# A change to a kernel

A Trainium2 kernel in raw Bass. Each change is traced through the code before it is run; then its result is given, and at the end why.

## The inputs

The reference program's inputs, by name, type and shape:

~~~text
x: float32 [3327, 128]
adj: float32 [3327, 3327]
L0_gnn_gcn_w: float32 [128, 128]
L0_gnn_gcn_b: float32 [128]
L0_gnn_ln_g: float32 [128]
L0_gnn_ln_b: float32 [128]
L0_gnn_w_in: float32 [128, 512]
L0_gnn_conv_w: float32 [256, 4]
L0_gnn_conv_b: float32 [256]
L0_gnn_w_xp: float32 [256, 40]
L0_gnn_w_dt: float32 [8, 256]
L0_gnn_b_dt: float32 [256]
L0_gnn_A_log: float32 [256, 16]
L0_gnn_D_skip: float32 [256]
L0_gnn_w_out: float32 [256, 128]
L1_gnn_W: float32 [128, 128]
L2_gnn_gat_W: float32 [3, 128, 128]
L2_gnn_gat_a: float32 [3, 256, 1]
L2_gnn_edge_Wih: float32 [384, 128]
L2_gnn_edge_Whh: float32 [384, 128]
L2_gnn_edge_bih: float32 [384]
L2_gnn_edge_bhh: float32 [384]
L2_gnn_node_Wih: float32 [384, 128]
L2_gnn_node_Whh: float32 [384, 128]
L2_gnn_node_bih: float32 [384]
L2_gnn_node_bhh: float32 [384]
L3_gnn_W1: float32 [64, 128]
L3_gnn_W2: float32 [64, 64]
L3_gnn_W3: float32 [64, 128]
L3_gnn_U1: float32 [2, 128, 128]
L3_gnn_U2: float32 [2, 128, 128]
L3_gnn_ln_g: float32 [128]
L3_gnn_ln_b: float32 [128]
~~~

## The kernel

This version passes the check below. Parts that the changes do not touch are left out, as marked.

~~~python
# ... lines 1 to 3 stand in the diff
F32 = mybir.dt.float32
BF16 = mybir.dt.bfloat16
I32 = mybir.dt.int32
ACT = mybir.ActivationFunctionType
ALU = mybir.AluOpType
AX = mybir.AxisListType.X
ds = bass.ds
N = 3327
P = 128
T = (N + P - 1) // P
NP = T * P
CW = 416
NCH = NP // CW
PW = 2 * P
NPC = NP // PW
BANK = 512
GROUPS = [(g, min(4, T - 4 * g)) for g in range((T + 3) // 4)]
DI = 256
DS = 16
DR = 8
HEADS = 3
# ... lines 25 to 31 stand in the diff
    def __init__(self, nc, name, ctx):
        self.nc, self.name, self.ctx, self.all, self.block = nc, name, ctx, [], None
    def sb(self, what, shape, dt=F32):
        return self.ctx.enter_context(self.nc.sbuf_tensor(f"{self.name}_{what}", shape, dt))
    def ps(self, what, shape, dt=F32):
        return self.ctx.enter_context(self.nc.psum_tensor(f"{self.name}_{what}", shape, dt))
    def sem(self, what):
        self.all.append(self.nc.alloc_semaphore(name=f"{self.name}_{what}"))
        return self.all[-1]
    def sems(self, what, n):
        return [self.sem(f"{what}{b}") for b in range(n)]
class Counter:
    def __init__(self, eng, sem):
        self.eng, self.sem, self.base, self.n, self.outer = eng, sem, 0, 0, []
    def __call__(self, op):
        op.then_inc(self.sem, 1)
        self.n += 1
        self.eng.wait_ge(self.sem, self.base + self.n)
    @contextmanager
    def loop(self, rounds, per):
        with self.eng.Fori(0, rounds) as i:
            self.outer.append((self.base, self.n))
            self.base, self.n = self.base + self.n + i * per, 0
            yield i
            assert self.n == per, f"a round counts {self.n}, not {per}"
        base, n = self.outer.pop()
        self.base, self.n = base, n + rounds * per
def signal(eng, op, sem, value):
    op.then_inc(sem, 1)
    eng.wait_ge(sem, value + 1)
def opens(eng, *sems):
    for s in sems:
        for one in s if isinstance(s, (list, tuple)) else (s,):
            eng.sem_inc(one, 1)
def apart(eng):
    eng.nop(nofuse=True)
# ... lines 68 to 70 left out
        st = Stage(nc, name, ctx)
# ... lines 72 to 75 left out
def pairs(eng, count, body):
    with eng.Fori(0, count // 2) as i:
        body(i, 0)
        body(i, 1)
    if count % 2:
        body(count // 2, 0)
def layer_norm(nc, k, name, src, dst, relu, scale=None, shift=None):
    with stage(nc, name) as st:
        mean, var = st.ps("mean", [P, 2, BANK]), st.ps("var", [P, 2, BANK])
        xc, sq, sd, rs = (st.sb(w, [P, 2, CW]) for w in ("xc", "sq", "sd", "rs"))
        s_mean, s_xc, s_sq, s_var, s_sd, s_out = (st.sems(w, 2) for w in ("mean", "xc", "sq", "var", "sd", "out"))
        s_v = st.sem("v")
# ... lines 88 to 90 left out
        def _(pe):
            opens(pe, s_mean, s_var)
            with pe.Fori(0, NCH // 2) as i:
                for b in range(2):
                    pe.wait_ge(s_xc[b], i + 1)
                    pe.matmul(mean[:, b, :CW], k.avg[:], src[:, cols(i, b)], start=True, stop=True).then_inc(s_mean[b], 1)
                for b in range(2):
                    pe.wait_ge(s_sq[b], i + 2)
                    pe.wait_ge(s_sd[b], i + 1)
                    pe.matmul(var[:, b, :CW], k.avg[:], sq[:, b, :], start=True, stop=True).then_inc(s_var[b], 1)
        @st.block.vector
        def _(v):
            opens(v, s_xc, s_out)
            own = Counter(v, s_v)
            per = 2 if relu else 6
# ... lines 106 to 131 left out
def by_tiles(nc, name, emit, place, width=P, scale=None):
    with stage(nc, name) as st:
        ps = st.ps("ps", [P, len(GROUPS), BANK])
        s_full, s_out = st.sems("full", len(GROUPS)), st.sems("out", 2)
        @st.block.tensor
        def _(pe):
            opens(pe, s_full)
            for g, n in GROUPS:
                for q in range(n):
                    op = emit(pe, ps[:, g, q * width:(q + 1) * width], 4 * g + q)
                op.then_inc(s_full[g], 1)
        def copies(eng, who):
            opens(eng, s_out[who])
            count = 0
            for g, n in GROUPS:
                if g % 2 != who:
                    continue
                eng.wait_ge(s_full[g], 2)
# ... lines 150 to 158 left out
            eng.wait_ge(s_out[who], count + 1)
# ... lines 160 to 168 left out
def rows_times(nc, k, name, src, w, dst, scale=None):
    by_tiles(nc, name, lambda pe, out, t: pe.matmul(out, src[:, t * P:(t + 1) * P], w, start=True, stop=True),
             rows_of(dst), scale=scale)
def spread(nc, k, name, vec, dst):
    with stage(nc, name) as st:
        diag = st.sb("diag", [P, T, P])
        ps = st.ps("ps", [P, len(GROUPS), BANK])
        s_diag, s_full, s_out = st.sem("diag"), st.sem("full"), st.sem("out")
        @st.block.vector
        def _(v):
            opens(v, s_diag)
            for t in range(T):
                v.tensor_scalar(diag[:, t, :], k.ident[:], vec[:, t:t + 1], None, ALU.mult).then_inc(s_diag, 1)
        @st.block.tensor
        def _(pe):
            opens(pe, s_full)
            for g, n in GROUPS:
                pe.wait_ge(s_diag, 4 * g + n + 1)
                pe.matmul(ps[:, g, 0:n * P], k.ones[:], diag[:, 4 * g:4 * g + n, :], start=True, stop=True).then_inc(s_full, 1)
        @st.block.scalar
        def _(a):
            opens(a, s_out)
            for g, n in GROUPS:
                a.wait_ge(s_full, g + 2)
                a.activation(rows_of(dst)(g, n), ps[:, g, 0:n * P], ACT.Copy).then_inc(s_out, 1)
            a.wait_ge(s_out, len(GROUPS) + 1)
# ... lines 195 to 201 left out
def vec_columns():
    at, found = 0, {}
    for name, n in VECS:
        found[name] = at
        at += n
    return found, at
VCOL, NVEC = vec_columns()
def setup(nc, k, d):
    with stage(nc, "setup") as st:
# ... lines 211 to 213 left out
        ps = st.ps("ps", [P, 7, BANK])
        small = st.ps("small", [P, 2 * HEADS])
        s_c, s_x, s_w, s_v, s_m = st.sem("const"), st.sem("x"), st.sem("w"), st.sem("vec"), st.sem("m")
        s_t, s_copy, s_wa, s_own, s_a = st.sem("t"), st.sem("copy"), st.sem("wa"), st.sem("own"), st.sem("act")
# ... lines 218 to 220 left out
        def _(sp):
# ... lines 222 to 225 left out
            sp.dma_start(xr[0:N - full * P, full, :], x[full * P:N, :]).then_inc(s_x, 16)
# ... lines 227 to 275 left out
        def _(v):
# ... lines 277 to 287 left out
            for g, n in GROUPS:
                v.wait_ge(s_t, g + 2)
                own(v.tensor_copy(k.XT[:, 4 * g * P:(4 * g + n) * P], ps[:, g, 0:n * P]))
                v.sem_inc(s_copy, 1)
            for g in range((NW + 3) // 4):
                n = min(4, NW - 4 * g)
                v.wait_ge(s_t, 7 + g + 2)
                for q in range(n):
                    j = 4 * g + q
                    rows, width = (DA if j == AT_W2 else P), (DA if j >= AT_W1 else P)
# ... lines 298 to 302 left out
        def _(pe):
# ... lines 304 to 306 left out
            for g, n in GROUPS:
                for q in range(n):
                    op = pe.transpose(ps[:, g, q * P:(q + 1) * P], xr[:, 4 * g + q, :], k.ident[:])
                op.then_inc(s_t, 1)
            pe.wait_ge(s_w, 16 * (len(WEIGHTS) + 4) + 1)
            for g in range((NW + 3) // 4):
                pe.wait_ge(s_copy, g + 2)
                for q in range(min(4, NW - 4 * g)):
                    j = 4 * g + q
                    rows, width = (DA if j >= AT_W1 else P), (DA if j == AT_W2 else P)
                    op = pe.transpose(ps[0:width, g, q * P:q * P + rows], wr[0:rows, j, 0:width], k.ident[0:rows, 0:rows])
                op.then_inc(s_t, 1)
# ... lines 319 to 322 left out
def adjacency_and_gcn(nc, k, adj, adjT):
    with stage(nc, "gcn") as st:
        row = st.sb("row", [P, 2, NP])
        AT = st.sb("AT", [P, 2, T, PW])
        junk = st.sb("junk", [P, NP], BF16)
        pick = st.sb("pick", [P, P])
        ps, acc = st.ps("ps", [P, 7, BANK]), st.ps("acc", [P, 2, PW])
        s_pad, s_own = st.sem("pad"), st.sem("own")
        s_row, s_deg, s_min = st.sems("row", 2), st.sems("deg", 2), st.sems("min", 2)
        s_tr, s_ev = st.sems("tr", 7), st.sems("ev", 7)
        s_acc, s_agg, s_diag, s_store = st.sems("acc", 2), st.sems("agg", 2), st.sems("diag", 2), st.sems("store", 2)
        @st.block.sync
        def _(sp):
            opens(sp, s_row)
            sp.wait_ge(s_pad, 2)
            def body(i, b):
                c = 2 * i + b
                for r in range(2):
                    sp.wait_ge(s_tr[6], 2 * c + r + 1)
# ... lines 342 to 345 left out
                    if isinstance(c, int) and c == NPC - 1 and r == 1:
                        n = N - (T - 1) * P
                        sp.dma_start(row[0:n, r, 0:N], adj[(T - 1) * P:N, :]).then_inc(s_row[r], 16)
                    else:
                        sp.dma_start(row[:, r, 0:N], adj[ds((2 * c + r) * P, P), :]).then_inc(s_row[r], 16)
            pairs(sp, NPC, body)
        @st.block.gpsimd
        def _(g):
            opens(g, s_pad)
            g.memset(row[:, :, N:NP], 0.0).then_inc(s_pad, 1)
        @st.block.tensor
        def _(pe):
            opens(pe, s_tr, s_acc)
            def body(i, b):
# ... lines 360 to 384 left out
        def _(v):
            opens(v, s_min, s_diag, s_ev[0::2])
            own = Counter(v, s_own)
            def body(i, b):
# ... lines 389 to 395 left out
                for r in range(2):
                    block = AT[:, b, ds(2 * c + r, 1), r * P:(r + 1) * P].rearrange("p o w -> p (o w)")
                    own(v.scalar_tensor_tensor(pick[:], block, 1.0, k.ident[:], ALU.mult, ALU.mult,
                                               accum_out=k.dn[:, ds(2 * c + r, 1)]))
# ... lines 400 to 405 left out
        def _(a):
            opens(a, s_deg, s_agg, s_store, s_ev[1::2])
            def body(i, b):
# ... lines 409 to 416 left out
                signal(a, a.activation(k.OT[:, ds(c * PW, PW)], acc[:, b, :], ACT.Relu,
                                       bias=k.vec[:, VCOL["L0_gnn_gcn_b"]:VCOL["L0_gnn_gcn_b"] + 1]), s_agg[b], i + 1)
# ... lines 419 to 423 left out
def inspect_adjacency(nc, k):
    with stage(nc, "inspect") as st:
        root, low, rowlow = st.sb("root", [P, T]), st.sb("low", [P, 1]), st.sb("rowlow", [1, 1])
        ps = st.ps("ps", [1, P])
        s_deg, s_root, s_low, s_t, s_own = st.sem("deg"), st.sem("root"), st.sem("low"), st.sem("t"), st.sem("own")
# ... lines 429 to 441 left out
        def _(a):
            opens(a, s_root)
            a.wait_ge(s_deg, 2)
            signal(a, a.activation(root[:], k.deg[:], ACT.Sqrt), s_root, 1)
        @st.block.tensor
        def _(pe):
            opens(pe, s_t)
            pe.wait_ge(s_low, 2)
            pe.transpose(ps[:], low[:], k.ident[:]).then_inc(s_t, 1)
def mamba_inputs(nc, k):
    with stage(nc, "min") as st:
# ... lines 453 to 460 left out
        s_own, s_act = st.sem("own"), st.sem("act")
# ... lines 462 to 545 left out
def mamba_scan(nc, k):
    with stage(nc, "scan") as st:
        dA, dB, H = (st.sb(w, [P, 2, 2, CW]) for w in ("dA", "dB", "H"))
        last = st.sb("last", [P, DS, 2])
# ... lines 550 to 553 left out
        s_bb, s_cc, s_dA, s_scan, s_dB, s_hc, s_y = (st.sems(w, 2) for w in ("bb", "cc", "dA", "scan", "dB", "hc", "y"))
        s_yz, s_wo, s_xt, s_own = st.sem("yz"), st.sem("wo"), st.sem("xt"), st.sem("own")
# ... lines 556 to 558 left out
        def _(pe):
            opens(pe, s_bb, s_cc, s_y, s_wo)
            with pe.Fori(0, NCH) as i:
# ... lines 562 to 569 left out
                for n in range(DS):
# ... lines 571 to 577 left out
                    op.then_inc(s_y[n % 2], 1)
# ... lines 579 to 584 left out
        def _(a):
            opens(a, s_dA)
            with a.Fori(0, NCH) as i:
                cols = ds(i * CW, CW)
                for n in range(DS):
                    b, u = n % 2, i * HALF + n // 2
                    a.wait_ge(s_scan[b], u + 1)
                    apart(a)
                    a.activation(dA[:, b, 0, :], k.DT[:, 0, cols], ACT.Exp, scale=k.alog[:, 0, n:n + 1]).then_inc(s_dA[b], 1)
                    a.activation(dA[:, b, 1, :], k.DT[:, 1, cols], ACT.Exp, scale=k.alog[:, 1, n:n + 1]).then_inc(s_dA[b], 1)
        @st.block.vector
        def _(v):
# ... lines 597 to 599 left out
            with own.loop(NCH, 2 * DS + 2) as i:
                cols = ds(i * CW, CW)
                for n in range(DS):
# ... lines 603 to 610 left out
                    v.wait_ge(s_y[b], u + 1)
                    signal(v, v.tensor_tensor(HC[:, b], H[:, b], cc[:, b:b + 1, :CW].to_broadcast([P, 2, CW]), ALU.mult), s_hc[b], u + 1)
                for b in range(2):
                    v.wait_ge(s_y[b], (i + 1) * HALF + 1)
# ... lines 615 to 620 left out
def adjacency_pass(nc, k, name, adjT, finish, per, signs=None):
    with stage(nc, name) as st:
        AT = st.sb("AT", [P, 2, T, PW])
        acc = st.ps("acc", [P, 2, BANK])
        if signs:
            mask = st.sb("mask", [P, 2, T, PW], BF16)
            sacc = st.ps("sacc", [18, 2, BANK])
            s_mask, s_sacc, s_sout = st.sems("mask", 2), st.sems("sacc", 2), st.sems("sout", 2)
        s_load, s_clear, s_acc, s_out = st.sems("load", 2), st.sems("clear", 2), st.sems("acc", 2), st.sems("out", 2)
        s_own = st.sem("own")
        @st.block.sync
        def _(sp):
            opens(sp, s_load)
            def body(i, b):
                sp.wait_ge(s_acc[b], i + 1)
                if signs:
                    apart(sp)
                    sp.wait_ge(s_mask[0], 2 * i + b + 1)
                    sp.wait_ge(s_mask[1], 2 * i + b + 1)
                sp.dma_start(AT[:, b], adjT[ds(2 * i + b, 1)].rearrange("o p t w -> p (o t) w")).then_inc(s_load[b], 16)
            pairs(sp, NPC, body)
        @st.block.tensor
        def _(pe):
            opens(pe, s_acc, *([s_sacc] if signs else []))
            def body(i, b):
# ... lines 646 to 653 left out
                op.then_inc(s_acc[b], 1)
# ... lines 655 to 663 left out
        def _(v):
            opens(v, s_clear, s_out, *([s_mask] if signs else []))
            own = Counter(v, s_own)
            def body(i, b):
# ... lines 668 to 676 left out
                v.wait_ge(s_acc[b], i + 2)
# ... lines 678 to 685 left out
        if signs:
            @st.block.scalar
            def _(a):
                opens(a, s_sout)
                def body(i, b):
                    c = 2 * i + b
                    for s in range(2):
                        a.wait_ge(s_sacc[s], c + 2)
                        signal(a, a.activation(signs[s][:, ds(c * PW, PW)], sacc[:, s, :PW], ACT.Copy), s_sout[s], c + 1)
                pairs(a, NPC, body)
def gru(nc, k, name, sup, w, bi, bh, weight):
    with stage(nc, name) as st:
        ps = st.ps("ps", [P, 2, 4, BANK])
        rg, zg, nt, ng, o = (st.sb(x, [P, 2, CW]) for x in ("r", "z", "nt", "ng", "o"))
        s_ps, s_rz, s_nt, s_n, s_out = (st.sems(x, 2) for x in ("ps", "rz", "nt", "n", "out"))
        s_own = st.sem("own")
# ... lines 702 to 745 left out
def split_gat_vectors(nc, k, V):
    with stage(nc, "split") as st:
        rest = st.sb("rest", [P, T, 6])
        s_own = st.sem("own")
        @st.block.vector
        def _(v):
            own = Counter(v, s_own)
            for part in range(3):
                own(v.tensor_copy(k.V3[:, :, 6 * part:6 * part + 6], V[:]))
                own(v.tensor_tensor(rest[:], V[:], k.V3[:, :, 6 * part:6 * part + 6], ALU.subtract))
                own(v.tensor_copy(V[:], rest[:]))
def attention_logits(nc, k, h, Gp, Gm, E):
    with stage(nc, f"elog{h}") as st:
        ps = st.ps("ps", [P, 2, 2, BANK])
        s_ps, s_out = st.sems("ps", 2), st.sems("out", 2)
        @st.block.tensor
        def _(pe):
            opens(pe, s_ps)
            with pe.Fori(0, NCH // 2) as i:
                for b in range(2):
                    cols = ds((2 * i + b) * CW, CW)
                    pe.wait_ge(s_out[b], 2 * i + 1)
                    for s, (x, y) in enumerate(((Gp, Gm), (Gm, Gp))):
                        pe.matmul(ps[:, b, s, :CW], k.gsel[:, 2 * h, :], x[:, cols], start=True, stop=False)
                        op = pe.matmul(ps[:, b, s, :CW], k.gsel[:, 2 * h + 1, :], y[:, cols], start=False, stop=True)
                    op.then_inc(s_ps[b], 1)
        @st.block.vector
        def _(v):
            opens(v, s_out)
            own = Counter(v, st.sem("own"))
            with own.loop(NCH // 2, 4) as i:
                for b in range(2):
                    cols = ds((2 * i + b) * CW, CW)
                    v.wait_ge(s_ps[b], i + 2)
                    for s in range(2):
                        own(v.tensor_scalar(E[:, s, cols], ps[:, b, s, :CW], 0.2, None, ALU.mult))
                        signal(v, v.tensor_tensor(E[:, s, cols], E[:, s, cols], ps[:, b, s, :CW], ALU.max), s_out[b], 2 * i + s + 1)
def attention_head(nc, k, h, adj, E, SUP):
    with stage(nc, f"head{h}") as st:
# ... lines 785 to 787 left out
        ps, acc = st.ps("ps", [P, 7, BANK]), st.ps("acc", [P, P])
        s_pad, s_own = st.sem("pad"), st.sem("own")
        s_row, s_L, s_P, s_PA = (st.sems(w, 2) for w in ("row", "L", "P", "PA"))
        s_tr, s_ev = st.sems("tr", 7), st.sem("ev")
        s_acc, s_sup = st.sem("acc"), st.sem("sup")
        HT2 = T // 2
        @st.block.gpsimd
        def _(g):
            opens(g, s_pad)
            g.memset(row[:, :, N:NP], 0.0).then_inc(s_pad, 1)
        @st.block.sync
        def _(sp):
            opens(sp, s_row)
            sp.wait_ge(s_pad, 2)
            def body(i):
                for b in range(2):
                    sp.wait_ge(s_PA[b], i + 1)
                    if isinstance(i, int) and b == 1:
                        n = N - (T - 1) * P
                        sp.dma_start(row[0:n, b, 0:N], adj[(T - 1) * P:N, :]).then_inc(s_row[b], 16)
                    else:
                        sp.dma_start(row[:, b, 0:N], adj[ds((2 * i + b) * P, P), :]).then_inc(s_row[b], 16)
            with sp.Fori(0, HT2 - 1) as i:
                body(i)
            body(HT2 - 1)
        @st.block.vector
        def _(v):
# ... lines 815 to 817 left out
            with own.loop(HT2, 8) as i:
                for b in range(2):
# ... lines 820 to 824 left out
                    v.wait_ge(s_tr[6], 2 * i + 1)
# ... lines 826 to 839 left out
                for b in range(2):
# ... lines 841 to 843 left out
                    v.wait_ge(s_acc, 2 * i + b + 2)
# ... lines 845 to 851 left out
        def _(a):
            opens(a, s_P, s_ev)
            with a.Fori(0, HT2) as i:
                def exps(b):
                    a.wait_ge(s_L[b], i + 2)
                    signal(a, a.activation(L[:, b, :], L[:, b, :], ACT.Exp, bias=ml[:, b:b + 1], accum_out=rs[:, b, 0:1]), s_P[b], i + 1)
                exps(0)
                exps(1)
                for b in range(2):
                    a.wait_ge(s_acc, 2 * i + b + 1)
                    for g, n in GROUPS:
                        a.wait_ge(s_tr[g], 2 * i + b + 2)
                        signal(a, a.activation(PT[:, 4 * g:4 * g + n, :], ps[:, g, 0:n * P].rearrange("p (t w) -> p t w", w=P), ACT.Copy),
                               s_ev, (2 * i + b) * 7 + g + 1)
        @st.block.tensor
        def _(pe):
            opens(pe, s_tr, s_acc)
            with pe.Fori(0, HT2) as i:
                for b in range(2):
                    pe.wait_ge(s_PA[b], i + 2)
                    pe.wait_ge(s_ev, (2 * i + b) * 7 + 1)
                    for g, n in GROUPS:
                        for q in range(n):
                            j = 4 * g + q
                            op = pe.transpose(ps[:, g, q * P:(q + 1) * P], L[:, b, j * P:(j + 1) * P], k.ident[:])
                        op.then_inc(s_tr[g], 1)
                    pe.wait_ge(s_sup, 2 * i + b + 1)
                    pe.wait_ge(s_ev, (2 * i + b + 1) * 7 + 1)
                    for j in range(T):
                        op = pe.matmul(acc[:], k.SW[:, j, :], PT[:, j, :], start=j == 0, stop=j == T - 1)
                    op.then_inc(s_acc, 1)
def queries_and_keys(nc, k, name, src, QT, KT):
    with stage(nc, name) as st:
        ps = st.ps("ps", [P, 3, BANK])
        q1 = st.sb("q1", [DA, CW])
        s_a, s_q1, s_q, s_copy = st.sem("a"), st.sem("q1"), st.sem("q"), st.sem("copy")
        @st.block.tensor
        def _(pe):
            opens(pe, s_a, s_q)
            with pe.Fori(0, NCH) as i:
                cols = ds(i * CW, CW)
                pe.wait_ge(s_copy, 2 * i + 1)
                pe.matmul(ps[0:DA, 0, :CW], k.wt[:, AT_W1, 0:DA], src[:, cols], start=True, stop=True)
                pe.matmul(ps[0:DA, 1, :CW], k.wt[:, AT_W3, 0:DA], src[:, cols], start=True, stop=True).then_inc(s_a, 1)
                pe.wait_ge(s_q1, i + 2)
                apart(pe)
                pe.matmul(ps[0:DA, 2, :CW], k.wt[0:DA, AT_W2, 0:DA], q1[:], start=True, stop=True).then_inc(s_q, 1)
        @st.block.scalar
        def _(a):
            opens(a, s_q1, s_copy)
            with a.Fori(0, NCH) as i:
                cols = ds(i * CW, CW)
                a.wait_ge(s_a, i + 2)
                signal(a, a.activation(q1[:], ps[0:DA, 0, :CW], ACT.Copy), s_q1, i + 1)
                signal(a, a.activation(KT[:, cols], ps[0:DA, 1, :CW], ACT.Copy), s_copy, 2 * i + 1)
# ... lines 907 to 1003 stand in the diff
        s_ps, s_out = st.sems("ps", 2), st.sems("out", 2)
        @st.block.tensor
        def _(pe):
            opens(pe, s_ps)
            with pe.Fori(0, NCH // 2) as i:
                for b in range(2):
                    pe.wait_ge(s_out[b], i + 1)
                    for n, (w, x) in enumerate(terms):
                        op = pe.matmul(ps[:, b, :CW], w, x[:, ds((2 * i + b) * CW, CW)], start=n == 0, stop=n == len(terms) - 1)
                    op.then_inc(s_ps[b], 1)
        @st.block.vector
        def _(v):
            opens(v, s_out)
            with v.Fori(0, NCH // 2) as i:
                for b in range(2):
                    cols = ds((2 * i + b) * CW, CW)
                    v.wait_ge(s_ps[b], i + 2)
                    signal(v, v.tensor_tensor(Z[:, cols], first[:, cols], ps[:, b, :CW], ALU.add), s_out[b], i + 1)
def program(nc, d, out, probes=()):
    adjT = nc.dram_tensor("adjT", (NPC, P, T, PW), F32).ap()
    probes = dict(probes)
    def probe(name, buf):
        if name in probes:
            with stage(nc, "probe_" + name) as st:
                s = st.sem("s")
                @st.block.sync
                def _(sp):
                    opens(sp, s)
                    sp.dma_start(probes[name], buf[:]).then_inc(s, 16)
                    sp.wait_ge(s, 17)
    with ExitStack() as ctx:
        def sb(name, shape, dt=F32):
            return ctx.enter_context(nc.sbuf_tensor(name, shape, dt))
        k = Kept()
        k.XT, k.HT, k.OT = sb("XT", [P, NP]), sb("HT", [P, NP]), sb("OT", [P, NP])
        k.ident, k.nident, k.avg, k.ones = (sb(n, [P, P]) for n in ("ident", "nident", "avg", "ones"))
        k.eps, k.vec, k.wt, k.gatw = sb("eps", [P, 1]), sb("vec", [P, NVEC]), sb("wt", [P, NW, P]), sb("gatw", [P, HEADS, P])
        k.wa, k.gsel = sb("wa", [P, 2 * HEADS]), sb("gsel", [18, 6, P])
        k.deg, k.rdeg, k.dinv, k.dn, k.least = (sb(n, [P, T]) for n in ("deg", "rdeg", "dinv", "dn", "least"))
        k.negative = sb("negative", [1, 1], I32)
        with ExitStack() as early:
# ... lines 1045 to 1052 left out
            with nc.sbuf_tensor("SW0", [P, T, P], F32) as k.SW:
# ... lines 1054 to 1068 left out
        with nc.sbuf_tensor("DB", [P, NP], F32) as DB:
# ... lines 1070 to 1076 left out
        with nc.sbuf_tensor("Gp", [18, NP], F32) as Gp, nc.sbuf_tensor("Gm", [18, NP], F32) as Gm:
            with nc.sbuf_tensor("V", [P, T, 6], F32) as V, nc.sbuf_tensor("V3", [P, T, 18], BF16) as k.V3:
# ... lines 1079 to 1084 left out
            with nc.sbuf_tensor("DNB", [P, NP], F32) as DNB:
                spread(nc, k, "spread2", k.dn, DNB)
                gru(nc, k, "gru1", k.OT, AT_EDGE, VCOL["L2_gnn_edge_bih"], VCOL["L2_gnn_edge_bhh"], DNB)
            with nc.sbuf_tensor("E2", [P, 2, NP], F32) as E2:
# ... lines 1089 to 1092 left out
        with nc.sbuf_tensor("DNB2", [P, NP], F32) as DNB:
# ... lines 1094 to 1099 left out
        with nc.sbuf_tensor("ZT", [P, NP], F32) as ZT, nc.sbuf_tensor("Xa", [P, T, P], F32) as Xa:
            src = k.HT
            for n in range(2):
                with nc.sbuf_tensor(f"QT{n}", [DA, NP], F32) as QT, nc.sbuf_tensor(f"KT{n}", [DA, NP], F32) as KT:
# ... lines 1104 to 1109 left out
                with nc.sbuf_tensor(f"RB{n}", [P, NP], F32) as RB:
# ... lines 1111 to 1113 left out
                if n == 0:
                    to_rows(nc, k, "xfrows", k.OT, k.SW)
                    with nc.sbuf_tensor("XaT", [P, NP], F32) as XaT:
# ... lines 1117 to 1119 left out
                else:
                    with nc.sbuf_tensor("XbT", [P, NP], F32) as XbT:
# ... lines 1122 to 1126 left out
def copy_all(nc, k, name, src, dst, scale=1.0):
    with stage(nc, name) as st:
        s = st.sem("s")
# ... lines 1130 to 1132 left out
def finish(nc, k, out):
    with stage(nc, "add") as st:
        s = st.sem("s")
        st.block.vector(lambda v: (opens(v, s), signal(v, v.tensor_tensor(k.XT[:], k.XT[:], k.HT[:], ALU.add), s, 1)))
    to_rows(nc, k, "outrows", k.XT, k.SW)
    with stage(nc, "store") as st:
        s = st.sem("s")
        full = N // P
        @st.block.sync
        def _(sp):
            opens(sp, s)
            sp.dma_start(out[0:full * P, :].rearrange("(t p) d -> p t d", p=P), k.SW[:, 0:full, :]).then_inc(s, 16)
            sp.dma_start(out[full * P:N, :], k.SW[0:N - full * P, full, :]).then_inc(s, 16)
            sp.wait_ge(s, 33)
# ... lines 1147 to 1165 left out
~~~

## The check

Each version is built for the chip and then run in the instruction-level simulator with its race detector on. The run must end, and the outputs must be finite and agree with the reference within bounds. A version can fail by a data race, a semaphore race, a deadlock, NaN or inf, wrong values, a read of memory that it has not written, or a refusal by the build. The simulator fills memory that was never written with NaN and refuses most reads of bytes that still belong to an earlier tile.

## Change 1, to the kernel above

~~~diff
--- before.py
+++ after.py
@@ -1,3 +1,4 @@
+import math
 from contextlib import ExitStack, contextmanager
 import concourse.bass as bass
 from concourse import mybir
@@ -25,7 +26,6 @@
 DA = 64
 MASKED = -9e15
 TOP_P = 0.9
-SEARCH = 24
 class Kept:
     pass
 class Stage:
@@ -907,97 +907,278 @@
                 a.wait_ge(s_q, i + 2)
                 signal(a, a.activation(QT[:, cols], ps[0:DA, 2, :CW], ACT.Copy), s_copy, 2 * i + 2)
 def top_p_attention(nc, k, name, QT, KT, X, Y):
-    LOWEST = -10.43
-    WIDTH = 10.5
+    LOWEST, HIGHEST = -10.43, 0.07
+    ROUNDS, BISECTIONS = 6, 40
+    Q = T // 2
+    E = W = None
     with stage(nc, name) as st:
-        Z, E = st.sb("Z", [P, 2, NP]), st.sb("E", [P, 2, NP])
+        E, W = st.sb("E", [P, 2, 2, NP]), k.OT
         PT, qs, junk = st.sb("PT", [P, T, P]), st.sb("qs", [DA, 2, P]), st.sb("junk", [P, NP], BF16)
-        mx, nmx, S, lo, cand, mass, step, goal, rm, ge = (
-            st.sb(w, [P, 2]) for w in ("mx", "nmx", "S", "lo", "cand", "mass", "step", "goal", "rm", "ge"))
-        lg, ps, acc = st.ps("lg", [P, 4, BANK]), st.ps("ps", [P, 3, BANK]), st.ps("acc", [P, P])
-        s_q, s_lg, s_z, s_max, s_E, s_A = (st.sems(w, n) for w, n in (("q", 2), ("lg", 4), ("z", 4), ("max", 2), ("E", 2), ("A", 2)))
-        s_tr, s_ev, s_acc, s_y, s_own = st.sem("tr"), st.sem("ev"), st.sem("acc"), st.sem("y"), st.sem("own")
-        H2 = T // 2
-        @st.block.tensor
-        def _(pe):
-            opens(pe, s_lg, s_tr, s_acc)
-            with pe.Fori(0, H2) as i:
-                for b in range(2):
-                    pe.wait_ge(s_q[b], i + 2)
+        part = st.sb("part", [P, 2, 2, NCH])
+        mx, nmx, mu, S, lnS, goal, rS, r4, rm = (st.sb(w, [P, 2, 2]) for w in ("mx", "nmx", "mu", "S", "lnS", "goal", "rS", "r4", "rm"))
+        t, d = st.sb("t", [P, 2, 2]), st.sb("d", [P, 2, 2])
+        F, f, gain, mid, away, far, width, hit, dd, dt, s2, sg = (
+            st.sb(w, [P, 2]) for w in ("F", "f", "gain", "mid", "away", "far", "width", "hit", "dd", "dt", "s2", "sg"))
+        bracket, side = st.sb("bracket", [P, 2, 2]), st.sb("side", [P, 2, 2], I32)
+        e, half, tau, extra = st.sb("e", [P, 2]), st.sb("half", [P, 2]), st.sb("tau", [P, 2]), st.sb("extra", [P, 2])
+        below, above, thr, open_ = (st.sb(w, [P, 2]) for w in ("below", "above", "thr", "open"))
+        top, cum, keep = st.sb("top", [P, 2, 8]), st.sb("cum", [P, 2, 8]), st.sb("keep", [P, 2, 8])
+        one8, count, some = st.sb("one8", [P, 8]), st.sb("count", [1, 1]), st.sb("some", [1, 1], I32)
+        lg, ps, acc, flag = st.ps("lg", [P, 3, BANK]), st.ps("ps", [P, 3, BANK]), st.ps("acc", [P, P]), st.ps("flag", [1, 2])
+        s_q, s_lg, s_z, s_max, s_E, s_lnS, s_A, s_tr, s_ev, s_acc, s_y = (
+            st.sem(w) for w in ("q", "lg", "z", "max", "E", "lnS", "A", "tr", "ev", "acc", "y"))
+        s_t, s_tau, s_extra, s_s2, s_sg, s_open, s_flag, s_own, s_pool, s_rare = (
+            st.sem(w) for w in ("t", "tau", "extra", "s2", "sg", "open", "flag", "own", "pool", "rare"))
+        def over_pairs(eng, body, own=None, per=0):
+            body(0, 0)
+            with (own.loop(Q // 2 - 1, 2 * per) if own else eng.Fori(0, Q // 2 - 1)) as i:
+                body(2 * i + 1, 1)
+                body(2 * i + 2, 0)
+            body(Q - 2, (Q - 2) % 2)
+            body(Q - 1, (Q - 1) % 2)
+        def is_last(p):
+            return isinstance(p, int) and p == Q - 1
+        def is_first(p):
+            return isinstance(p, int) and p == 0
+        @st.block.tensor
+        def _(pe):
+            opens(pe, s_lg, s_tr, s_acc, s_flag)
+            def logits(p):
+                for q in range(2):
+                    pe.wait_ge(s_q, 2 * p + q + 2)
                     for j in range(NCH):
-                        m = j % 4
-                        pe.wait_ge(s_z[m], 2 * (2 * i + b) + j // 4 + 1)
-                        pe.matmul(lg[:, m, :CW], qs[:, b, :], KT[:, j * CW:(j + 1) * CW], start=True, stop=True).then_inc(s_lg[m], 1)
-                for b in range(2):
-                    u = 2 * i + b
-                    pe.wait_ge(s_A[b], i + 2)
+                        n = NCH * (2 * p + q) + j
+                        pe.wait_ge(s_z, max(n - 2, 0) + 1 if isinstance(n, int) else n - 1)
+                        pe.matmul(lg[:, j % 3, :CW], qs[:, q, :], KT[:, j * CW:(j + 1) * CW], start=True, stop=True).then_inc(s_lg, 1)
+            def products(p, b):
+                for q in range(2):
+                    u = 2 * p + q
+                    pe.wait_ge(s_A, u + 2)
                     for g, n in GROUPS:
                         pe.wait_ge(s_ev, 7 * u + max(0, g - 2) + 1)
-                        for q in range(n):
-                            j = 4 * g + q
-                            op = pe.transpose(ps[:, g % 3, q * P:(q + 1) * P], E[:, b, j * P:(j + 1) * P], k.ident[:])
+                        for r in range(n):
+                            j = 4 * g + r
+                            op = pe.transpose(ps[:, g % 3, r * P:(r + 1) * P], E[:, b, q, j * P:(j + 1) * P], k.ident[:])
                         op.then_inc(s_tr, 1)
                     pe.wait_ge(s_y, u + 1)
                     pe.wait_ge(s_ev, 7 * (u + 1) + 1)
                     for j in range(T):
                         op = pe.matmul(acc[:], PT[:, j, :], X[:, j, :], start=j == 0, stop=j == T - 1)
                     op.then_inc(s_acc, 1)
+            def body(p, b):
+                if not is_first(p):
+                    products(p - 1, 1 - b)
+                if not is_last(p):
+                    logits(p + 1)
+                pe.wait_ge(s_open, p + 2)
+                apart(pe)
+                pe.matmul(flag[:], k.ones[:, 0:1], open_[:], start=True, stop=True).then_inc(s_flag, 1)
+            logits(0)
+            over_pairs(pe, body)
+            products(Q - 1, (Q - 1) % 2)
         @st.block.scalar
         def _(a):
-            opens(a, s_q, s_z, s_E, s_ev, s_y)
-            with a.Fori(0, H2) as i:
-                for b in range(2):
-                    u = 2 * i + b
-                    a.wait_ge(s_lg[3], 4 * i + 1)
-                    signal(a, a.activation(qs[:, b, :], QT[:, ds(u * P, P)], ACT.Copy), s_q[b], i + 1)
-                    a.wait_ge(s_A[b], i + 1)
+            opens(a, s_q, s_z, s_E, s_lnS, s_ev, s_y)
+            def exponentials(p, b):
+                for q in range(2):
+                    u = 2 * p + q
+                    a.wait_ge(s_lg, (NCH * (u - 1) if not isinstance(u, int) or u > 1 else 0) + 1)
+                    signal(a, a.activation(qs[:, q, :], QT[:, ds(u * P, P)], ACT.Copy), s_q, u + 1)
+                if not isinstance(p, int) or p > 1:
+                    a.wait_ge(s_tr, 14 * (p - 1) + 1)
+                for q in range(2):
+                    u = 2 * p + q
                     for j in range(NCH):
-                        m = j % 4
-                        a.wait_ge(s_lg[m], 2 * u + j // 4 + 2)
-                        signal(a, a.activation(Z[:, b, j * CW:(j + 1) * CW], lg[:, m, :CW], ACT.Copy), s_z[m], 2 * u + j // 4 + 1)
-                    a.wait_ge(s_max[b], i + 2)
-                    a.wait_ge(s_tr, 14 * i + 1)
-                    signal(a, a.activation(E[:, b, 0:N], Z[:, b, 0:N], ACT.Exp, bias=nmx[:, b:b + 1], accum_out=S[:, b:b + 1]), s_E[b], i + 1)
-                for b in range(2):
-                    u = 2 * i + b
+                        a.wait_ge(s_lg, NCH * u + j + 2)
+                        n = min(CW, N - j * CW)
+                        signal(a, a.activation(E[:, b, q, j * CW:j * CW + n], lg[:, j % 3, :n], ACT.Copy,
+                                               accum_out=part[:, b, q, j:j + 1]), s_z, NCH * u + j + 1)
+                for q in range(2):
+                    a.wait_ge(s_max, 2 * p + q + 2)
+                    signal(a, a.activation(E[:, b, q, 0:N], E[:, b, q, 0:N], ACT.Exp, bias=nmx[:, b, q:q + 1],
+                                           accum_out=S[:, b, q:q + 1]), s_E, 2 * p + q + 1)
+                signal(a, a.activation(lnS[:, b, :], S[:, b, :], ACT.Ln), s_lnS, p + 1)
+            def results(p, b):
+                for q in range(2):
+                    u = 2 * p + q
                     a.wait_ge(s_acc, u + 1)
                     for g, n in GROUPS:
                         a.wait_ge(s_tr, 7 * u + g + 2)
                         signal(a, a.activation(PT[:, 4 * g:4 * g + n, :], ps[:, g % 3, 0:n * P].rearrange("p (t w) -> p t w", w=P), ACT.Copy),
                                s_ev, 7 * u + g + 1)
                     a.wait_ge(s_acc, u + 2)
-                    signal(a, a.activation(Y[:, ds(u, 1), :].rearrange("p o w -> p (o w)"), acc[:], ACT.Copy, scale=rm[:, b:b + 1]), s_y, u + 1)
+                    signal(a, a.activation(Y[:, ds(u, 1), :].rearrange("p o w -> p (o w)"), acc[:], ACT.Copy, scale=rm[:, b, q:q + 1]), s_y, u + 1)
+            def body(p, b):
+                if not is_first(p):
+                    results(p - 1, 1 - b)
+                if not is_last(p):
+                    exponentials(p + 1, 1 - b)
+            exponentials(0, 0)
+            over_pairs(a, body)
+            results(Q - 1, (Q - 1) % 2)
+        @st.block.gpsimd
+        def _(g):
+            opens(g, s_tau, s_extra, s_sg)
+            own = Counter(g, s_pool)
+            own(g.memset(e[:], 2.718281828459045))
+            own(g.memset(half[:], 0.5))
+            def spread_of(p):
+                g.wait_ge(s_s2, p + 2)
+                signal(g, g.tensor_tensor(sg[:], s2[:], half[:], ALU.pow), s_sg, p + 1)
+            def body(p, b):
+                for r in range(ROUNDS + 1):
+                    n = (ROUNDS + 1) * p + r + 1
+                    g.wait_ge(s_t, n + 1)
+                    apart(g)
+                    x = t[:, r % 2, :] if r < ROUNDS else bracket[:, 1, :]
+                    signal(g, g.tensor_tensor(tau[:], e[:], x, ALU.pow), s_tau, n)
+                    if r < ROUNDS - 1:
+                        if r:
+                            own(g.tensor_tensor(dt[:], t[:, r % 2, :], t[:, 1 - r % 2, :], ALU.subtract))
+                        signal(g, g.tensor_tensor(extra[:], tau[:], r4[:, b, :], ALU.mult), s_extra, (ROUNDS - 1) * p + r + 1)
+                if not is_last(p):
+                    spread_of(p + 1)
+            spread_of(0)
+            over_pairs(g, body, own, ROUNDS - 2)
         @st.block.vector
         def _(v):
-            opens(v, s_max, s_A)
+            opens(v, s_max, s_A, s_t, s_s2, s_open)
             own = Counter(v, s_own)
-            own(v.memset(E[:, :, N:NP], 0.0))
-            with own.loop(H2, 2 + 3 + 7 * SEARCH + 4) as i:
-                for b in range(2):
-                    for m in range(4):
-                        v.wait_ge(s_z[m], 2 * (2 * i + b) + 3)
-                    own(v.tensor_reduce(mx[:, b:b + 1], Z[:, b, 0:N], AX, ALU.max))
-                    signal(v, v.tensor_scalar(nmx[:, b:b + 1], mx[:, b:b + 1], -1.0, None, ALU.mult), s_max[b], i + 1)
-                for b in range(2):
-                    v.wait_ge(s_E[b], i + 2)
-                own(v.tensor_scalar(goal[:], S[:], TOP_P, None, ALU.mult))
-                own(v.tensor_scalar(lo[:], mx[:], LOWEST, None, ALU.add))
-                own(v.memset(step[:], WIDTH / 2))
+            own(v.memset(E[:, :, :, N:NP], 0.0))
+            own(v.memset(W[:, N:NP], 0.0))
+            own(v.memset(one8[:], 1.0))
+            def maxima(p, b):
+                for q in range(2):
+                    v.wait_ge(s_z, NCH * (2 * p + q + 1) + 1)
+                    own(v.tensor_reduce(mx[:, b, q:q + 1], E[:, b, q, 0:N], AX, ALU.max))
+                    signal(v, v.tensor_scalar(nmx[:, b, q:q + 1], mx[:, b, q:q + 1], -1.0, None, ALU.mult), s_max, 2 * p + q + 1)
+                own(v.tensor_reduce(mu[:, b, :], part[:, b], AX, ALU.add))
+                own(v.scalar_tensor_tensor(mu[:, b, :], mu[:, b, :], 1.0 / N, nmx[:, b, :], ALU.mult, ALU.add))
+            def first_guess(p, b):
+                v.wait_ge(s_E, 2 * p + 3)
+                v.wait_ge(s_lnS, p + 2)
+                own(v.reciprocal(rS[:, b, :], S[:, b, :]))
+                own(v.tensor_scalar(r4[:, b, :], rS[:, b, :], 4.0, None, ALU.mult))
+                own(v.tensor_scalar(goal[:, b, :], S[:, b, :], TOP_P, None, ALU.mult))
+                own(v.tensor_tensor(s2[:], lnS[:, b, :], mu[:, b, :], ALU.subtract))
+                signal(v, v.tensor_scalar(s2[:], s2[:], -math.log(N), 0.005, ALU.add, ALU.max), s_s2, p + 1)
+                own(v.scalar_tensor_tensor(f[:], s2[:], 2.0, mu[:, b, :], ALU.mult, ALU.add))
+                own(v.memset(bracket[:, 0, :], LOWEST))
+                own(v.memset(bracket[:, 1, :], HIGHEST))
+                v.wait_ge(s_sg, p + 2)
+                own(v.tensor_scalar(gain[:], sg[:], math.sqrt(2) / 0.1755, None, ALU.mult))
+                own(v.scalar_tensor_tensor(f[:], sg[:], -1.28 * math.sqrt(2), f[:], ALU.mult, ALU.add))
+                signal(v, v.tensor_scalar(t[:, 0, :], f[:], -10.2, -0.01, ALU.max, ALU.min), s_t, (ROUNDS + 1) * p + 1)
+            def search_round(p, b, r):
+                n = (ROUNDS + 1) * p + r + 1
+                now, last = r % 2, 1 - r % 2
+                v.wait_ge(s_tau, n + 1)
+                for q in range(2):
+                    own(v.scalar_tensor_tensor(junk[:, 0:N], E[:, b, q, 0:N], tau[:, q:q + 1], E[:, b, q, 0:N],
+                                               ALU.is_ge, ALU.mult, accum_out=F[:, q:q + 1]))
+                own(v.tensor_tensor(f[:], F[:], rS[:, b, :], ALU.mult))
+                own(v.tensor_scalar(side[:, 0, :], f[:], TOP_P, None, ALU.is_ge))
+                own(v.tensor_scalar(side[:, 1, :], f[:], TOP_P, None, ALU.is_lt))
+                for end in range(2):
+                    apart(v)
+                    op = v.copy_predicated(bracket[:, end, :], side[:, end, :], t[:, now, :])
+                    if r < ROUNDS - 1 or end == 0:
+                        own(op)
+                    else:
+                        signal(v, op, s_t, n + 1)
+                if r == ROUNDS - 1:
+                    return
+                v.wait_ge(s_extra, (ROUNDS - 1) * p + r + 2)
+                own(v.scalar_tensor_tensor(d[:, now, :], extra[:], -TOP_P, f[:], ALU.add, ALU.add))
+                if r:
+                    own(v.tensor_tensor(dd[:], d[:, now, :], d[:, last, :], ALU.subtract))
+                    own(v.scalar_tensor_tensor(dd[:], dd[:], -1.0, dd[:], ALU.mult, ALU.max))
+                    own(v.tensor_scalar(dd[:], dd[:], 1e-9, None, ALU.max))
+                    own(v.reciprocal(dd[:], dd[:]))
+                    own(v.scalar_tensor_tensor(far[:], dt[:], -1.0, dt[:], ALU.mult, ALU.max))
+                    own(v.tensor_tensor(far[:], far[:], dd[:], ALU.mult))
+                    own(v.scalar_tensor_tensor(far[:], gain[:], 1.0 / 3.0, far[:], ALU.mult, ALU.max))
+                    own(v.scalar_tensor_tensor(gain[:], gain[:], 3.0, far[:], ALU.mult, ALU.min))
+                own(v.tensor_tensor(far[:], d[:, now, :], gain[:], ALU.mult))
+                own(v.tensor_tensor(far[:], far[:], t[:, now, :], ALU.add))
+                own(v.tensor_tensor(mid[:], bracket[:, 0, :], bracket[:, 1, :], ALU.add))
+                own(v.tensor_tensor(width[:], bracket[:, 1, :], bracket[:, 0, :], ALU.subtract))
+                own(v.scalar_tensor_tensor(mid[:], mid[:], 0.5, far[:], ALU.mult, ALU.subtract))
+                own(v.scalar_tensor_tensor(away[:], mid[:], -1.0, mid[:], ALU.mult, ALU.max))
+                own(v.scalar_tensor_tensor(hit[:], away[:], 2.0, width[:], ALU.mult, ALU.is_ge))
+                own(v.tensor_tensor(mid[:], mid[:], hit[:], ALU.mult))
+                signal(v, v.tensor_tensor(t[:, last, :], far[:], mid[:], ALU.add), s_t, n + 1)
+            def bisect(b):
+                n = 0
+                v.sem_clear(s_rare)
+                for op in (lambda: v.memset(thr[:], 0.0), lambda: v.memset(width[:], 0.5)):
+                    op().then_inc(s_rare, 1)
+                v.wait_ge(s_rare, 2)
+                with v.Fori(0, BISECTIONS):
+                    v.sem_clear(s_rare)
+                    v.tensor_tensor(tau[:], thr[:], width[:], ALU.add).then_inc(s_rare, 1)
+                    v.wait_ge(s_rare, 1)
+                    for q in range(2):
+                        v.scalar_tensor_tensor(junk[:, 0:N], E[:, b, q, 0:N], tau[:, q:q + 1], E[:, b, q, 0:N],
+                                               ALU.is_ge, ALU.mult, accum_out=F[:, q:q + 1]).then_inc(s_rare, 1)
+                        v.wait_ge(s_rare, 2 + q)
+                    v.tensor_tensor(hit[:], F[:], goal[:, b, :], ALU.is_ge).then_inc(s_rare, 1)
+                    v.wait_ge(s_rare, 4)
+                    v.tensor_tensor(hit[:], hit[:], width[:], ALU.mult).then_inc(s_rare, 1)
+                    v.wait_ge(s_rare, 5)
+                    v.tensor_tensor(thr[:], thr[:], hit[:], ALU.add).then_inc(s_rare, 1)
+                    v.wait_ge(s_rare, 6)
+                    v.tensor_scalar(width[:], width[:], 0.5, None, ALU.mult).then_inc(s_rare, 1)
+                    v.wait_ge(s_rare, 7)
+            def threshold(p, b):
+                v.wait_ge(s_tau, (ROUNDS + 1) * (p + 1) + 1)
+                for q in range(2):
+                    own(v.scalar_tensor_tensor(W[:, 0:N], E[:, b, q, 0:N], tau[:, q:q + 1], E[:, b, q, 0:N],
+                                               ALU.is_lt, ALU.mult, accum_out=below[:, q:q + 1]))
+                    apart(v)
+                    own(v.max(top[:, q, :], W[:]))
+                own(v.tensor_tensor(above[:], S[:, b, :], below[:], ALU.subtract))
+                for q in range(2):
+                    own(v.tensor_tensor_scan(cum[:, q, :], one8[:], top[:, q, :], above[:, q:q + 1], ALU.mult, ALU.add))
+                own(v.tensor_tensor(open_[:], cum[:, :, 7], goal[:, b, :], ALU.is_lt))
+                own(v.tensor_tensor(hit[:], above[:], goal[:, b, :], ALU.is_ge))
+                signal(v, v.tensor_tensor(open_[:], open_[:], hit[:], ALU.add), s_open, p + 1)
+                own(v.tensor_tensor(cum[:], cum[:], top[:], ALU.subtract))
+                for q in range(2):
+                    own(v.tensor_scalar(keep[:, q, :], cum[:, q, :], goal[:, b, q:q + 1], 2.0, ALU.is_ge, ALU.mult))
+                own(v.tensor_tensor(keep[:], keep[:], top[:], ALU.add))
+                own(v.tensor_reduce(thr[:], keep[:], AX, ALU.min))
+                v.wait_ge(s_flag, p + 2)
                 apart(v)
-                with own.loop(SEARCH, 7):
-                    own(v.tensor_tensor(cand[:], lo[:], step[:], ALU.add))
-                    for b in range(2):
-                        own(v.scalar_tensor_tensor(junk[:, 0:N], Z[:, b, 0:N], cand[:, b:b + 1], E[:, b, 0:N],
-                                                   ALU.is_ge, ALU.mult, accum_out=mass[:, b:b + 1]))
-                    own(v.tensor_tensor(ge[:], mass[:], goal[:], ALU.is_ge))
-                    own(v.tensor_tensor(ge[:], ge[:], step[:], ALU.mult))
-                    own(v.tensor_tensor(lo[:], lo[:], ge[:], ALU.add))
-                    own(v.tensor_scalar(step[:], step[:], 0.5, None, ALU.mult))
-                for b in range(2):
-                    own(v.scalar_tensor_tensor(E[:, b, 0:N], Z[:, b, 0:N], lo[:, b:b + 1], E[:, b, 0:N],
-                                               ALU.is_ge, ALU.mult, accum_out=mass[:, b:b + 1]))
-                    own(v.tensor_scalar(mass[:, b:b + 1], mass[:, b:b + 1], 1e-12, None, ALU.max))
-                    signal(v, v.reciprocal(rm[:, b:b + 1], mass[:, b:b + 1]), s_A[b], i + 1)
+                own(v.tensor_reduce(count[:], flag[:], AX, ALU.add))
+                own(v.tensor_scalar(some[:], count[:], 0.5, None, ALU.is_ge))
+                apart(v)
+                found = v.value_load(some[0:1, 0:1])
+                with v.If(found != 0):
+                    bisect(b)
+                for q in range(2):
+                    own(v.scalar_tensor_tensor(E[:, b, q, 0:N], E[:, b, q, 0:N], thr[:, q:q + 1], E[:, b, q, 0:N],
+                                               ALU.is_ge, ALU.mult, accum_out=F[:, q:q + 1]))
+                    own(v.tensor_scalar(F[:, q:q + 1], F[:, q:q + 1], 1e-12, None, ALU.max))
+                    signal(v, v.reciprocal(rm[:, b, q:q + 1], F[:, q:q + 1]), s_A, 2 * p + q + 1)
+            def body(p, b):
+                for r in range(ROUNDS):
+                    search_round(p, b, r)
+                    if r == 3 and not is_last(p):
+                        maxima(p + 1, 1 - b)
+                threshold(p, b)
+                if not is_last(p):
+                    first_guess(p + 1, 1 - b)
+            maxima(0, 0)
+            first_guess(0, 0)
+            start = own.n
+            body(0, 0)
+            per = own.n - start
+            with own.loop(Q // 2 - 1, 2 * per) as i:
+                body(2 * i + 1, 1)
+                body(2 * i + 2, 0)
+            body(Q - 2, (Q - 2) % 2)
+            body(Q - 1, (Q - 1) % 2)
 def add_products(nc, k, name, terms, Z, first):
     with stage(nc, name) as st:
         ps = st.ps("ps", [P, 2, BANK])
~~~

### Trace

1. The hunks in order.
 - An import of `math`; `SEARCH` goes.
 - `top_p_attention` is replaced. Its SBUF: `E` [P,2,2,NP], `W = k.OT`, `part` and many [P,2]-sized tiles. Its PSUM: `lg` with 3 banks (was 4), `ps` with 3, `acc` [P,P] and a new `flag` [1,2].
 - Semaphore lists become single counters: `s_q`, `s_lg`, `s_z`, `s_max`, `s_E`, `s_A`. New ones are `s_lnS`, `s_t`, `s_tau`, `s_extra`, `s_s2`, `s_sg`, `s_open`, `s_flag`, `s_pool` and `s_rare`.
 - Tensor block: `logits`, `products`, flag matmul. Scalar block: `exponentials`, `results`. A GpSimd block with `pow`. Vector block: search rounds, `threshold`, conditional `bisect`.

2. Constants. T = 3454 // 128 = 26, NP = 3328, NCH = 8, Q = 13, and GROUPS has 7 entries, the last with n = 2. `over_pairs` runs p = 0, then five rounds giving 1..10, then 11 with slot 1 and 12 with slot 0. All 13 pairs appear once and slots alternate.

3. Space. Old `Z` plus `E` were 2·2·13312 = 53248 bytes per partition; the new `E` is 53248. `PT`, `qs` and `junk` stay. The small tiles add under 1 KiB, so growth is small and the total is not formed.

4. Search handshake, Vector against GpSimd. `s_t` opens at 1. `first_guess` adds one with value 7p+1, rounds 0..4 add one with value n+1 = 7p+r+2, and round 5 adds one with value 7p+7. That is 7 per pair. GpSimd waits n+1 with n = 7p+r+1. For p = 0, r = 0 it waits 2, which `first_guess` supplies; at r = 6 it waits 8, which round 5 supplies. `s_tau` is signalled with value n, and `threshold` waits 7(p+1)+1 = 8. These agree.

5. Can `t` be overwritten while GpSimd still reads it for `dt`? In round r Vector writes `t[:, last, :]` after `v.wait_ge(s_extra, (ROUNDS - 1) * p + r + 2)`. GpSimd completes `dt` through `own(...)` before it signals `s_extra`. Rounds 1..4 give 4 counts, matching `own, ROUNDS - 2`. `s_s2` and `s_sg` pair at p+2. `sg` is rewritten only after the next `s_s2`, by which time its Vector readers have completed. No fault there.

6. Query buffer. `exponentials` rewrites `qs[:, q, :]` for u after `s_lg` reaches 8(u-1)+1, so the 8 matmuls of u-2 have ended (u = 2: value 9). Order holds.

7. Logit banks. Tensor writes `lg[:, j % 3, :CW]` and waits `max(n - 2, 0) + 1 if isinstance(n, int) else n - 1`, with n = 8u + j. Scalar reads `lg[:, j % 3, :n]` and increments `s_z` once per chunk, the counter opening at 1.
 - n = 3 (u = 0, j = 3): bank 0, wait 2, so one copy (index 0) is done. Bank 0 was last used by index 0. Correct.
 - n = 7: bank 1, wait 6, five copies (0..4) done. Bank 1 was last used by index 4. Correct.

8. What happens where u changes, since 8 is not a multiple of 3 and the bank follows j, not n? For u = 0, j = 6 uses bank 0 and j = 7 uses bank 1. Then n = 8 (u = 1, j = 0) uses bank 0 again. Its wait is 7, so six copies (indices 0..5) are done. Bank 0's last user is index 6, whose copy needs `s_z` at 8. The wait is one short. For n = 9 (j = 1, bank 1) the wait is 8, so copies 0..6 are done, yet bank 1 holds index 7. Short by one again. n = 10 (j = 2, bank 2) has predecessor index 5 and is covered.

9. Does another wait order n = 8 after copy 6? `pe.wait_ge(s_q, 2 * p + q + 2)` with p = 0, q = 1 asks for 3. Scalar writes both `qs` copies at the head of `exponentials`, before any chunk copy, so 3 is reached early. Nothing else stands between n = 7 and n = 8 on the tensor queue. Scalar's copy 6 waits `s_lg` >= 8, met by matmul index 6 itself, and so does not exclude matmul 8. Matmul 8 may thus write bank 0 while copy 6 reads it, or before. Tensor order among matmuls does not order it against a Scalar read. By the Trainium skill's PSUM page, a TensorE write and a ScalarE access in one bank and quadrant at once is a collision with wrong reads. Here even the bytes are the same.

10. Middle and last pairs. In the loop n is symbolic and the wait is n-1, the same value. At p = 6, q = 1, n = 104 goes to bank 0, waits 103, and so covers copies 0..101; bank 0 was used by index 102. At p = 12, q = 1, n = 200 waits 199, covering 0..197, while index 198 is in bank 0. For q = 0 the shortfall in the count is the same, but `s_q` for u = 2p comes after the preceding pair's copies in Scalar order, and each `signal` waits for completion, so that boundary is covered. The q = 1 boundary has no such cover, in every pair.

11. Could a cycle stop the run before? Tensor does `logits(0)`; Scalar copies; Vector `maxima(0)` waits `s_z` 9 and 17; Scalar's `Exp` waits `s_max` 2 and 3; `first_guess(0)` waits `s_E` 3 and `s_lnS` 2. In body 0 Tensor runs `logits(1)` and then waits `s_open` 2, while Vector's round 3 runs `maxima(1)`, whose copies Scalar makes. `threshold(0)` raises `s_open`, and the flag matmul follows. No cycle, and the boundary of step 8 is met within `logits(0)`.

12. The remaining places. `E` slot reuse waits `s_tr` at 14(p-1)+1, covering pair p-2. `flag` is read before `s_A` is raised. `acc` and `flag` are smaller than a bank, and `results(p-1)` can read `acc` while the flag matmul writes; whether they share a bank depends on the allocator and stays open. In `bisect`, `s_rare` is incremented, cleared and waited on only by Vector, each clear after the final wait. `W = k.OT` depends on left-out lines 1104 to 1126 for whether `k.OT` is live, so nothing is concluded.

13. Weighing. The missing order in steps 8 to 10 is in the printed counts for every pair and is met first, in pair 0, between the tensor write of `lg` bank 0 for chunk 8 and the Scalar read for chunk 6. The possible shared bank of `acc` and `flag` and the use of `k.OT` rank below it. The forecast is a data race in PSUM.

Verdict before the run: it fails with a data race (chance of passing: 4 in 100).

### Result

The version failed with a data race.

~~~text
PsumBankConflict: PSUM bank conflict (core 0): Activation READ(topp0_lg) and the earlier PE WRITE(topp0_lg) both use PSUM bank 0, partitions 0-31, and nothing orders them: the earlier instruction is PE instruction #7617 and engine Activation is only synchronized with PE instructions through #7615.
Prior Instruction I-7271 :  PE Matmult wait:S[topp0_z]>=7 out=[dt.float32@topp0_lg_set:[[1536, 128], [1, 416]]] in=[dt.float32@KT0_set:[[3328, 64], [1, 416]], dt.float32@topp0_qs_set+128:[[256, 64], [1, 128]]] start_tensor_calc=True stop_tensor_calc=True tile_size=(64, 128) tile_position=(0, 0)  update:S[topp0_lg]++1
Current Instruction I-8259 : ACT Activation wait:S[topp0_lg]>=8 out=[dt.float32@topp0_E_set+2496:[[13312, 128], [1, 416]], dt.float32@topp0_part_set+6:[[32, 128], [1, 1]]] in=[dt.float32@topp0_lg_set:[[1536, 128], [1, 416]], 0, 1, 0] func=ActivationFunctionType.Copy  update:S[topp0_z]++1
~~~

## Trying a fix

Step 8 found it: PE's `topp0_qs_set+128` write with `topp0_z` >= 7 is chunk 8, and Activation's `topp0_E_set+2496` read with `topp0_lg` >= 8 is copy 6. Chunks `j` 0 and 1 need a wait of `n`; the others keep `n - 1`, in both branches.

~~~diff
--- before.py
+++ after.py
@@ -949,5 +949,6 @@
                     for j in range(NCH):
                         n = NCH * (2 * p + q) + j
-                        pe.wait_ge(s_z, max(n - 2, 0) + 1 if isinstance(n, int) else n - 1)
+                        free = n if j < 2 else n - 1
+                        pe.wait_ge(s_z, max(free, 1) if isinstance(n, int) else free)
                         pe.matmul(lg[:, j % 3, :CW], qs[:, q, :], KT[:, j * CW:(j + 1) * CW], start=True, stop=True).then_inc(s_lg, 1)
             def products(p, b):
~~~

Chunk 8 now waits 8, so copy 6 has ended, and chunk 9 waits 9, covering copy 7. Chunks 0 to 2 still wait 1. Every added count comes from a copy whose matmul precedes the wait, so no cycle arises, and no space is added. What remains is a hidden fault: in the last pair no `logits` call orders the `flag` matmul after Scalar's `acc` read, which matters only if the two share a bank. Chance of passing: 73 in 100.

The patched version passed the check.

The pass confirms the race gone, and the check reported nothing further; the patched version was not run on a chip. In the message `topp0_qs_set+128` is an input of the PE instruction and `topp0_E_set+2496` an output of the Activation; the bank that PE writes and Activation reads is in `topp0_lg`. The patch cures the fault and keeps the running counter. Chunks with `j` below 2 now wait for the copy two chunks back, which is the last use of their bank. The doubt over `flag` and `acc`, which the try called a hidden fault, showed no fault in this run; whether they share a bank is still not printed.

## Why change 1 failed

The deciding rule is the message's: same bank and partitions, nothing ordering the two accesses. Before the change, four banks followed `m = j % 4`, 8 is a multiple of 4, and each bank had its own `s_lg[m]` and `s_z[m]`, so a wait always counted that bank's copies.

A chip can meet this fault: by the Trainium skill's PSUM page, two such accesses that overlap raise an error and can return wrong reads, and a matmul that runs before the copy replaces chunk 6's logits.

The trace in hindsight. The forecast was right, for the real cause. Steps 8 and 9 decided it.

One step is too broad. Step 12: "`results(p-1)` can read `acc` while the flag matmul writes". For p from 1 to 11, `logits(p + 1)` waits for `s_q` counts that Scalar gives only after `results(p - 1)`, and the flag matmul follows. Only p = 12, with no such `logits`, leaves an overlap open. The patched version has the same lines and its run reported nothing there.

Step 12's doubt over `k.OT` rested on left-out lines; the passing run shows no fault from it. Step 10's later pairs were not reached by the failing run, which stopped in pair 0.

To carry over. When separate per-bank semaphores become one running counter, check for each bank index that the wait covers the last copy out of that bank, above all where an inner loop restarts the index and its length, like 8 over 3 banks, is not a multiple of the bank count.
